# A change to a kernel

A Trainium2 kernel in raw Bass. Each change is traced through the code before it is run; then its result is given, and at the end why.

## The inputs

From the reference program:

~~~python
kernel_name = 'mk_conv_seq_d2_conv_nhwc384_r4_8acd6d'
~~~

The reference program's inputs, by name, type and shape:

~~~text
x: float32 [16, 16, 16, 96]
L0_conv_n1_g: float32 [96]
L0_conv_n1_b: float32 [96]
L0_conv_w_in: float32 [96, 192]
L0_conv_b_in: float32 [192]
L0_conv_k_conv: float32 [3, 3, 1, 192]
L0_conv_on_g: float32 [192]
L0_conv_on_b: float32 [192]
L0_conv_w_out: float32 [192, 96]
L0_conv_b_out: float32 [96]
L0_conv_n2_g: float32 [96]
L0_conv_n2_b: float32 [96]
L0_conv_w1: float32 [96, 384]
L0_conv_b1: float32 [384]
L0_conv_w2: float32 [384, 96]
L0_conv_b2: float32 [96]
L1_conv_norm1_scale: float32 [96]
L1_conv_norm1_bias: float32 [96]
L1_conv_Wu: float32 [96, 96]
L1_conv_bu: float32 [96]
L1_conv_Wg: float32 [96, 96]
L1_conv_bg: float32 [96]
L1_conv_A: float32 [96, 96]
L1_conv_norm2_scale: float32 [96]
L1_conv_norm2_bias: float32 [96]
L1_conv_mlp_w1: float32 [96, 384]
L1_conv_mlp_b1: float32 [384]
L1_conv_mlp_w2: float32 [384, 96]
L1_conv_mlp_b2: float32 [96]
~~~

## The kernel

This version passes the check below. Parts that the changes do not touch are left out, as marked.

~~~python
from contextlib import ExitStack
import concourse.bass as bass
from concourse import mybir
F32 = mybir.dt.float32
F32R = mybir.dt.float32r
ALU = mybir.AluOpType
ACT = mybir.ActivationFunctionType
IMAGES, SIDE, D = 16, 16, 96
INNER, HIDDEN, STEPS = 2 * D, 4 * D, 8
DECAY, GAIN = 0.6, 0.4
P = 128
TOKENS = SIDE * SIDE
TILES = IMAGES // 2
TILE = 2 * TOKENS
CHUNKS = TILE // P
HB = INNER - P
HJ = HIDDEN // P
ROW = SIDE + 2
IMG = (SIDE + 1) * ROW
BANK = 512
AT_A = BANK - IMG
AT_B = ROW + 2
# ... lines 23 to 25 left out
HALF_STEPS = 2 * (STEPS - 1)
WARM_TAIL = (1, 3)
T_BANK = 0
# ... lines 29 to 35 stand in the diff
COLS = (["n1_g", "n1_b", "b_inA", "b_inB"] + [f"kA{t}" for t in range(9)] + [f"kB{t}" for t in range(9)]
        + ["on_gA", "on_gB", "on_bA", "on_bB", "n2_g", "n2_b", "b1_0", "b1_1", "b1_2",
# ... lines 38 to 44 stand in the diff
def peeled(i, k):
    return isinstance(i, int) and i == k
def is_last(t):
    return peeled(t, TILES - 1)
def wait(engine, sem, count):
    if not isinstance(count, int) or count > 0:
        engine.wait_ge(sem, count)
def build(nc, x, cols_d, rows_d, w0_d, w1_d, mix_d, ident_d, out):
    x_d = x.rearrange("(t i p) f -> t p i f", i=2, p=P)
    out_d = out.rearrange("(t i p) f -> t p i f", i=2, p=P)
    with ExitStack() as ctx:
        def sb(name, cols, dt=F32, rows=P):
            return ctx.enter_context(nc.sbuf_tensor(name, [rows, cols], dt))
        def sem(name):
            return ctx.enter_context(nc.semaphore(name))
        pA = ctx.enter_context(nc.psum_tensor("pA", [P, 2 * BANK], F32))
        pM = ctx.enter_context(nc.psum_tensor("pM", [P, 2 * BANK], F32))
        bank = {b: ctx.enter_context(nc.psum_tensor(f"bank{b}", [P, 512], F32)) for b in (0, 1, 4, 5)}
        bank[2], bank[3] = pA[:, 0:BANK], pA[:, BANK:2 * BANK]
        bank[6], bank[7] = pM[:, 0:BANK], pM[:, BANK:2 * BANK]
        pB = bank[1]
# ... lines 66 to 69 left out
        mix = sb("mix", 2 * TOKENS)
        ident = sb("ident", P)
        ones = sb("ones", P)
        onbA, onbB = sb("onbA", P), sb("onbB", P)
# ... lines 74 to 79 stand in the diff
            ("wi_l", 384), ("w1_l", 384), ("m1_l", 384), ("ug_l", 2 * D)))
        woA_f, woB_f = sb("woA_f", D), sb("woB_f", D)
        woA, woBB = sb("woA", D), sb("woBB", 2 * D)
# ... lines 83 to 88 left out
        def col(name, n=P):
            k = COLS.index(name)
            return cols[0:n, k:k + 1]
        x_all = sb("x_all", TILES * CHUNKS * D)
        st1, var1, rs1 = sb("st1", 12), sb("var1", 4), sb("rs1", 4)
# ... lines 94 to 98 left out
        xn1, xn2, xn3, xn4 = (sb(f"xn{k}", CHUNKS * D) for k in (1, 2, 3, 4))
        xc1, xc2 = (sb(f"xc{k}", TILE) for k in (1, 2))
        xh1, xh2, xh3, xh4 = (sb(f"xh{k}", TILE, F32R) for k in (1, 2, 3, 4))
        xl1, xl2, xl3, xl4 = (sb(f"xl{k}", TILE, F32R) for k in (1, 2, 3, 4))
        cA = [sb(f"cA{k}", (2 * SIDE + 1) * SIDE) for k in range(2)]
        cB = [sb(f"cB{k}", TOKENS) for k in range(2)]
        local = sb("local", 2 * 2 * INNER)
        mixed = sb("mixed", 2 * 2 * INNER)
        mcA, mcB = sb("mcA", TILE), sb("mcB", TOKENS)
        xb, x2 = sb("xb", CHUNKS * D), sb("x2", CHUNKS * D)
# ... lines 109 to 112 left out
        x4, x4b, y = sb("x4", CHUNKS * D), sb("x4b", CHUNKS * D), sb("y", CHUNKS * D)
        hid1 = sb("hid1", HJ * TILE)
        s = {n: sem(n) for n in (
# ... lines 116 to 122 stand in the diff
            "bn2_step", "var2_ready", "ln2_step", "xn2_ready", "x2b_ready", "tr2_done", "x2_split", "x2_lo",
            "hid_psum", "gelu_done", "w2_done", "x3_ready",
            "bn3_step", "var3_ready", "ln3_step", "xn3_ready", "tr3_done", "x3_split", "x3_lo", "gu_psum",
# ... lines 126 to 129 left out
        def x_tile(t):
            return x_all[:, bass.ts(t, CHUNKS * D)]
        def x_landed(t):
            return s[("x_even_loaded", "x_odd_loaded")[t % 2]], 16 * (t // 2) + 16
        def half(h):
            return slice(h * TOKENS, (h + 1) * TOKENS)
        def rec(k, h):
            return bank[REC_BANK[2 * h + k % 2]][0:D, 0:TOKENS]
        def run(engine, body0, body1, turn, head=lambda i: None):
# ... lines 139 to 164 left out
        def scan_order(v):
            return v[0:D, :].rearrange("c (i p a) -> c i a p", i=2, a=2)
        def scan_psum():
            return bank[0][0:D, :].rearrange("c (i a p) -> c i a p", i=2, a=2)
        def p_home(c):
            return pM if c == 1 else pA
        def conv_count(c, k, grp):
            return k if c == 0 else 16 * c - 8 + 2 * k - 1 + grp
        def tap_views(c, k):
            dy, dx = TAPS[k]
            atA, atB = AT_A + dy * ROW + dx, AT_B + dy * ROW + dx
            shifted = (p_home(c)[:, atA:atA + (2 * SIDE + 1) * ROW], pB[:, atB:atB + SIDE * ROW])
# ... lines 177 to 182 stand in the diff
        def _(sp):
            def load_x(t):
# ... lines 185 to 205 left out
        def _(pool):
# ... lines 207 to 214 left out
            for k, (row, op) in enumerate(((xh1, ALU.mult), (xl1, ALU.subtract))):
# ... lines 216 to 219 left out
            def split_low(lo, v, hi):
                return pool.tensor_tensor(lo[0:D, :], v[0:D, :], hi[0:D, :].bitcast(F32), ALU.subtract)
            def inverse_std(rs, var, step):
                pool.tensor_tensor(rs[:, :], var[:, :], power[:, :], ALU.pow).then_inc(step, 1)
            def minus_mean(ng, st, step):
                pool.tensor_tensor(ng[:, :], st[:, 1:12:3], minus[:, :], ALU.mult).then_inc(step, 1)
            def normalize(xn, v, ng, rs, ready):
                for k in range(CHUNKS):
                    pool.tensor_scalar(xn[:, k * D:(k + 1) * D], v[:, k * D:(k + 1) * D], ng[:, k:k + 1],
                                       rs[:, k:k + 1], ALU.add, ALU.mult).then_inc(ready, 1)
            def add_row(res, v, row, ready):
                pool.tensor_tensor(res.rearrange("p (k c) -> p k c", c=D),
                                   v.rearrange("p (k c) -> p k c", c=D),
                                   row.unsqueeze(1).broadcast_to([P, CHUNKS, D]), ALU.add).then_inc(ready, 1)
# ... lines 234 to 242 stand in the diff
                for lhs, name in ((lhs_ug, "s3"), (lhs_m1, "s4")):
                    pool.tensor_scalar(lhs[0:D, :], ident[0:D, 0:D], -1.0 / D, col(name, D), ALU.add, ALU.mult)\
                        .then_inc(s["lhs1_ready"], 1)
            def setup_w1_low():
                pool.wait_ge(s["w1_high"], 2)
                pool.tensor_tensor(w1_l[0:D, :], w1_f[0:D, :], w1_h[0:D, :].bitcast(F32), ALU.subtract)\
                    .then_inc(s["w1_low"], 1)
            def setup_w_out():
                pool.wait_ge(s["wo_copied"], WO_COPIES)
                pool.wait_ge(s["rows_loaded"], 16)
                pool.tensor_tensor(brow[:, :], brow_p[:, :], rows[:, 0:D], ALU.add).then_inc(s["brow_ready"], 1)
                pool.wait_ge(s["onb_ready"], 4)
                for k, (res, v, lo, hi) in enumerate(((woA, woA_f, 0, P), (woB0, woB_f, 0, HB),
                                                      (woB1, woB_f, HB, P))):
                    wait(pool, s["wo_ready"], k)
                    pool.tensor_tensor(res[lo:hi, :], v[lo:hi, :], wo_mean[lo:hi, :], ALU.add)\
                        .then_inc(s["wo_ready"], 1)
                pool.wait_ge(s["wo_ready"], 3)
            def setup2():
                for count, low, v, high in ((3, ug_l, ug_f, ug_h), (4, m1_l, m1_f, m1_h)):
                    pool.wait_ge(s["prep_high"], count)
                    pool.tensor_tensor(low[0:D, :], v[0:D, :], high[0:D, :].bitcast(F32), ALU.subtract)\
                        .then_inc(s["prep_low"], 1)
            def body0(i):
                n, f, c, m, g = i + 2, i + 1, i, i - 1, i - 2
                def ln1_std():
                    pool.wait_ge(s["var1_ready"], n + 1)
                    wait(pool, s["xn1_ready"], 4 * n)
                    inverse_std(rs1, var1, s["ln1_step"])
                if peeled(i, 1):
                    ln1_std()
                if tile_known(f) and not peeled(f, 0):
# ... lines 275 to 280 stand in the diff
                    split_low(xl2, xc2, xh2).then_inc(s["x2_lo"], 1)
                if tile_known(g):
                    add_row(x_tile(g), x2[:, :], rows[:, D:2 * D], s["x2b_ready"])
                if tile_known(n) and not peeled(i, 1):
# ... lines 285 to 291 stand in the diff
                    if peeled(i, 1):
                        setup_w1_low()
# ... lines 294 to 344 left out
        def _(act):
            act.dma_start(cols[:, :], cols_d).then_inc(s["cols_loaded"], 16)
            act.dma_start(ident[:, :], ident_d).then_inc(s["ident_loaded"], 16)
            def split_high(xc, xh, src, done):
                act.activation(xc, src, ACT.Copy).then_inc(done, 1)
                act.activation(xh, src, ACT.Copy).then_inc(done, 1)
            def w0s(name, n=P):
                return w0[0:n, W0[name][0]:W0[name][1]]
# ... lines 353 to 361 stand in the diff
                for res, name in ((onbA, "on_bA"), (onbB, "on_bB")):
                    act.activation(res[:, :], ones[:, :], ACT.Copy, scale=col(name)).then_inc(s["onb_ready"], 1)
                act.wait_ge(s["w0_loaded"], 16)
                for res, w, name in ((woA_f, "w_outA", "on_gA"), (woB_f, "w_outB", "on_gB")):
                    act.activation(res[:, :], w0s(w), ACT.Copy, scale=col(name)).then_inc(s["onb_ready"], 1)
            def setup_w1():
                act.wait_ge(s["w0_rest_loaded"], 16)
                act.activation(w1_f[0:D, :], w0s("w1", D), ACT.Copy, scale=col("n2_g", D)).then_inc(s["w1_high"], 1)
                act.wait_ge(s["w1_high"], 1)
                act.activation(w1_h[0:D, :], w1_f[0:D, :], ACT.Copy).then_inc(s["w1_high"], 1)
            def setup_w_out():
                act.wait_ge(s["wo_psum"], 1)
                act.activation(brow_p[:, :], bank[0][:, P:P + D], ACT.Copy).then_inc(s["wo_copied"], 1)
                act.activation(wo_mean[:, :], bank[0][:, P + D:P + 2 * D], ACT.Copy, scale=-1.0 / INNER)\
                   .then_inc(s["wo_copied"], 1)
                for j in range(HJ):
                    act.activation(B[f"b1_{j}"], bank[0][:, j:j + 1], ACT.Identity, bias=col(f"b1_{j}"))\
                       .then_inc(s["wo_copied"], 1)
            def setup1():
                act.wait_ge(s["w1_loaded"], 16)
                act.activation(a_half[0:D, :], w1[0:D, W1["A"][0]:W1["A"][1]], ACT.Copy, scale=0.5)\
                   .then_inc(s["l1_copied"], 1)
                act.wait_ge(s["l1_psum"], 1)
                for k, name in enumerate(("u", "g")):
                    act.activation(B[name][0:D], bank[6][0:D, 2 * D + k:2 * D + k + 1], ACT.Identity,
                                   bias=col(f"b{name}", D)).then_inc(s["l1_copied"], 1)
                for j in range(HJ):
                    act.activation(B[f"m1_{j}"], bank[6][:, 2 * D + 2 + j:2 * D + 3 + j], ACT.Identity,
                                   bias=col(f"m1_{j}")).then_inc(s["l1_copied"], 1)
                act.activation(ug_f[0:D, :], bank[6][0:D, 0:2 * D], ACT.Copy).then_inc(s["l1_copied"], 1)
            def setup_m1():
                act.wait_ge(s["l1_psum"], 2)
                act.activation(m1_f[0:D, :], bank[7][0:D, 0:384], ACT.Copy).then_inc(s["l1_copied"], 1)
            def setup2():
                act.wait_ge(s["l1_copied"], L1_COPIES)
                for name, source, scale in (("u_neg_half", "u", -0.5), ("g_half", "g", 0.5)):
                    act.activation(B[name][0:D], B[source][0:D], ACT.Copy, scale=scale)\
                       .then_inc(s["prep_high"], 1)
                act.activation(ug_h[0:D, :], ug_f[0:D, :], ACT.Copy).then_inc(s["prep_high"], 1)
                act.activation(m1_h[0:D, :], m1_f[0:D, :], ACT.Copy).then_inc(s["prep_high"], 1)
# ... lines 402 to 408 left out
            def split3(f):
                if tile_known(f):
# ... lines 411 to 413 left out
                    act.activation(xh3[0:D, :], bank[T_BANK][0:D, :], ACT.Copy).then_inc(s["x3_split"], 1)
            def normalize1(n):
                if not tile_known(n):
                    return
                act.wait_ge(s["ln1_step"], n + 1)
# ... lines 419 to 425 stand in the diff
                if not tile_known(f):
# ... lines 427 to 432 stand in the diff
                           .then_inc(s["tap0_done"], 1)
                        continue
                    wait(act, s["cT_done"], 2 * (f - 2) + 1 + grp)
                    act.activation(acc, src, ACT.Copy, scale=col(("kA0", "kB0")[grp]))\
                       .then_inc(s["tap0_done"], 1)
            def body0(i):
                n, f, m, g = i + 2, i + 1, i - 1, i - 2
                if tile_known(m):
                    for k in range(2):
# ... lines 442 to 444 left out
                        act.activation(local[:, k * 384:(k + 1) * 384], bank[4 + k][:, 0:384],
                                       ACT.Copy).then_inc(s["local_ready"], 1)
# ... lines 447 to 459 stand in the diff
                elif tile_known(f):
                    split1()
# ... lines 462 to 464 left out
                def split2():
# ... lines 466 to 468 left out
                    split_high(xc2[0:D, :], xh2[0:D, :], ln2_bank(g)[0:D, :], s["x2_split"])
                if tile_known(g) and not mix_first(g):
                    split2()
                if tile_known(m):
                    wait(act, s["mtr_done"], m)
                    wait(act, s["varm_ready"], m)
                    for a in range(2):
                        act.wait_ge(s["mix_done"], 2 * m + a + 1)
                        act.activation(mixed[:, a * 384:(a + 1) * 384], bank[4 + a][:, 0:384],
                                       ACT.Copy).then_inc(s["mixed_ready"], 1)
# ... lines 479 to 482 left out
                if tile_known(m):
                    act.wait_ge(s["mtr_done"], m + 1)
                    wait(act, s["wout_done"], m)
                    act.activation(mcA[:, :], bank[4][:, :], ACT.Copy).then_inc(s["mc_ready"], 1)
# ... lines 487 to 494 stand in the diff
                    setup2()
                if peeled(i, TILES):
# ... lines 497 to 500 left out
                if peeled(i, -2):
                    setup_diag()
                if not peeled(i, 0) and not first_w_in:
# ... lines 504 to 512 stand in the diff
                    first_taps(f)
                if peeled(i, TILES - 1):
                    normalize3(0)
            def evac_gu(c):
                if tile_known(c):
# ... lines 518 to 520 left out
                    act.activation(th[c % 2][0:D, :], bank[g_bank][0:D, :], ACT.Tanh, bias=B["g_half"][0:D],
                                   scale=0.5).then_inc(s["gu_ready"], 1)
                    act.wait_ge(s["gu_psum"], 2 * c + 2)
                    act.activation(nu[c % 2][0:D, :], bank[u_bank][0:D, :], ACT.Identity,
                                   bias=B["u_neg_half"][0:D], scale=-0.5).then_inc(s["gu_ready"], 1)
            def scale_rows(xn, v, rs, ready):
                for k in range(CHUNKS):
                    act.activation(xn[:, k * D:(k + 1) * D], v[:, k * D:(k + 1) * D], ACT.Copy,
                                   scale=rs[:, k:k + 1]).then_inc(ready, 1)
# ... lines 530 to 544 left out
            def body1(i):
# ... lines 546 to 564 left out
                if tile_known(m):
# ... lines 566 to 568 left out
                    act.activation(xh4[0:D, :], bank[T_BANK][0:D, :], ACT.Copy).then_inc(s["x4_split"], 1)
# ... lines 570 to 572 left out
        def _(dve):
            def pairs(v):
                return [v[:, 2 * a * D:2 * (a + 1) * D].rearrange("p (j c) -> p c j", j=2) for a in range(2)]
            def stats(st, var, sources, width, eps, step, ready, t, between=lambda a: None):
# ... lines 577 to 579 left out
                dve.wait_ge(step, 2 * t + 2)
                between(1)
                dve.tensor_scalar(var[:, :], st[:, 2:12:3], 1.0 / width, eps, ALU.mult, ALU.add).then_inc(ready, 1)
# ... lines 583 to 588 stand in the diff
                dve.tensor_scalar(lhs_w[0:D, 0:D], ident[0:D, 0:D], -1.0 / D, col("n1_g", D),
                                  ALU.add, ALU.mult).then_inc(s["lhs_ready"], 1)
                dve.tensor_copy(lhs_w[0:D, D:D + 1], col("n1_b", D)).then_inc(s["lhs_ready"], 1)
# ... lines 592 to 606 stand in the diff
                dve.tensor_tensor(x_tile(e), psum[:, 0:384], x_tile(e), ALU.add).then_inc(s["x3_ready"], 1)
            def ln3_stats(n, between=lambda h: None):
                dve.wait_ge(s["x3_ready"], n + 1)
                wait(dve, s["ln3_step"], n)
                stats(st3, var3, pairs(x_tile(n)), D, EPS1, s["bn3_step"], s["var3_ready"], n, between)
            def ln3_low(f):
                if tile_known(f):
                    dve.wait_ge(s["x3_split"], f + 1)
                    wait(dve, s["gu_psum"], 2 * f)
                    dve.tensor_tensor(xl3[0:D, :], bank[T_BANK][0:D, :], xh3[0:D, :].bitcast(F32), ALU.subtract)\
                       .then_inc(s["x3_lo"], 1)
            def ln4_low(m):
                if tile_known(m):
                    dve.wait_ge(s["x4_split"], m + 1)
                    wait(dve, s["hid1_psum"], 3 * m)
                    dve.tensor_tensor(xl4[0:D, :], bank[T_BANK][0:D, :], xh4[0:D, :].bitcast(F32), ALU.subtract)\
# ... lines 623 to 628 left out
            def body0(i):
                n, c, m, e = i + 2, i, i - 1, i - 3
                def tap(k, groups=(0, 1)):
                    if not tile_known(c):
                        return
                    for grp in groups:
# ... lines 635 to 640 stand in the diff
                            dve.wait_ge(s["conv_step"], conv_count(c, k - 1, grp))
                        dve.scalar_tensor_tensor(out=acc, in0=src, scalar=col(f"k{'AB'[grp]}{k}"), in1=acc,
                                                 op0=ALU.mult, op1=ALU.add).then_inc(s["conv_step"], 1)
                if peeled(i, -2):
                    setup_p()
                if peeled(i, -1):
                    setup_lhs()
                def ln1_stats(between=lambda grp: None):
# ... lines 649 to 660 stand in the diff
                    residual3(e, bank[7])
                if peeled(i, TILES):
                    ln3_low(0)
                tap(4)
                if peeled(i, 0):
                    ln1_stats()
                tap(5)
# ... lines 668 to 676 left out
                tap(6)
                mixed_stats(1)
                tap(7, [0])
                if tile_known(m):
                    dve.wait_ge(s["bnm_step"], 2 * m + 2)
                    dve.tensor_scalar(varm[:, :], stm[:, 2:12:3], 1.0 / INNER, EPS0, ALU.mult, ALU.add)\
                       .then_inc(s["varm_ready"], 1)
                tap(7, [1])
                tap(8)
                if peeled(i, TILES):
                    first_h(0)
                if tile_known(m):
                    dve.wait_ge(s["xb_ready"], m + 1)
                    dve.wait_ge(s["lnm_step"], m + 1)
# ... lines 691 to 693 left out
                    for k in range(CHUNKS):
                        at = 2 * (k % 2) + k // 2
                        dve.scalar_tensor_tensor(out=x2[:, k * D:(k + 1) * D], in0=w_out_bank(m)[:, k * D:(k + 1) * D],
                                                 scalar=rsm[:, at:at + 1], in1=xb[:, k * D:(k + 1) * D],
                                                 op0=ALU.mult, op1=ALU.add).then_inc(s["x2_ready"], 1)
# ... lines 699 to 710 left out
            def first_h(c):
                dve.wait_ge(s["gu_ready"], 2 * c + 2)
                wait(dve, s["h8_ready"], 2 * (c - 1))
                dve.scalar_tensor_tensor(out=hs[c % 2][0:D, :], in0=th[c % 2][0:D, :], scalar=-1.0,
                                         in1=nu[c % 2][0:D, :], op0=ALU.add, op1=ALU.mult).then_inc(s["q_ready"], 1)
# ... lines 716 to 731 left out
            def body1(i):
# ... lines 733 to 735 left out
                if tile_known(m):
# ... lines 737 to 739 left out
                    dve.tensor_tensor(x4[:, :], bank[T_BANK][:, 0:384], x_tile(m), ALU.add)\
# ... lines 741 to 745 left out
                else:
                    step(c, 0)
# ... lines 748 to 756 stand in the diff
                if tile_known(g):
                    dve.wait_ge(s["x4b_ready"], g + 1)
                    wait(dve, s["y_stored"], 16 * g)
                    dve.wait_ge(s["m2_done"], g + 1)
                    dve.tensor_tensor(y[:, :], bank[V_BANK][:, 0:384], x4b[:, :], ALU.add)\
# ... lines 762 to 769 left out
        def _(pe):
            def wc0(name, lo=0, hi=None, n=P):
                a, b = W0[name]
                return w0[0:n, a + lo:b if hi is None else a + hi]
            def wc1(name, lo=0, hi=None, n=P):
                a, b = W1[name]
                return w1[0:n, a + lo:b if hi is None else a + hi]
            def setup_w_in():
                pe.wait_ge(s["w_in_loaded"], 16)
                pe.wait_ge(s["lhs_ready"], 4)
                pe.matmul(bank[5][0:D + 1, 0:384], lhs_w[0:D, :], wc0("w_in", n=D), start=True, stop=True)
                pe.matmul(bank[5][0:D + 1, 0:P], lhs_bA[:, :], ident[:, :], start=False, stop=True,
                          skip_group_check=True)
                pe.matmul(bank[5][0:D + 1, P:P + HB], lhs_bB[0:HB, :], ident[0:HB, 0:HB], start=False, stop=True,
                          skip_group_check=True)
                pe.matmul(bank[5][0:D + 1, 3 * P - HB:3 * P], lhs_bB[0:HB, :], ident[0:HB, 0:HB], start=False,
                          stop=True, skip_group_check=True).then_inc(s["lhs_psum"], 1)
            def keep_warm(count):
                pe.wait_ge(s["ones_set"], 1)
                moving = ones[:, :].unsqueeze(1).broadcast_to([P, 2, P])
# ... lines 790 to 802 stand in the diff
                                     start=k == 0, stop=k == 8)
                    if k == 8:
                        last.then_inc(s["first_b_psum"], 1)
            def setup_w_out():
                pe.wait_ge(s["x1_split"], 4)
# ... lines 808 to 810 left out
                for j in range(HJ):
                    pe.matmul(bank[0][:, j:j + 1], wc0("w1", j * P, (j + 1) * P, D), col("n2_b", D),
# ... lines 813 to 818 left out
            def setup1():
                pe.wait_ge(s["w1_loaded"], 16)
                pe.wait_ge(s["conv_step"], conv_count(1, 8, 0))
                pe.wait_ge(s["lhs1_ready"], 2)
                pe.matmul(bank[6][0:D, 2 * D:2 * D + 1], wc1("Wu", n=D), col("c3", D), start=True, stop=True)
                pe.matmul(bank[6][0:D, 2 * D + 1:2 * D + 2], wc1("Wg", n=D), col("c3", D), start=True, stop=True)
                for j in range(HJ):
                    pe.matmul(bank[6][:, 2 * D + 2 + j:2 * D + 3 + j], wc1("m1", j * P, (j + 1) * P, D),
                              col("c4", D), start=True, stop=True)
                pe.matmul(bank[6][0:D, 0:2 * D], lhs_ug[0:D, :], w1[0:D, 0:2 * D], start=True, stop=True)\
                  .then_inc(s["l1_psum"], 1)
# ... lines 830 to 839 stand in the diff
                pe.matmul(dst, wh, xh, start=first, stop=False)
                pe.matmul(dst, wh, xl, start=False, stop=False)
                return pe.matmul(dst, wl, xh, start=False, stop=last)
            def mlp1(g, j, psum):
# ... lines 844 to 847 left out
                w = slice(P * j, P * (j + 1))
                three_passes(psum[:, :], w1_h[0:D, w], w1_l[0:D, w], xh2[0:D, :], xl2[0:D, :])\
                    .then_inc(s["hid_psum"], 1)
            def mlp2(e, j, psum):
                pe.wait_ge(s["gelu_done"], 3 * e + max(j + 1, 2))
                for k in range(CHUNKS):
                    last = pe.matmul(psum[:, k * D:(k + 1) * D],
# ... lines 855 to 857 left out
                if j == HJ - 1:
                    last.then_inc(s["w2_done"], 1)
# ... lines 860 to 868 left out
            def gu(f, k):
                if k == 0:
                    pe.wait_ge(s["x3_lo"], f + 1)
                    if peeled(f, 0):
                        pe.wait_ge(s["prep_high"], L1_HIGH)
                        pe.wait_ge(s["prep_low"], 2)
                        pe.wait_ge(s["conv_step"], conv_count(TILES - 1, 8, 1))
# ... lines 876 to 878 left out
            def ln2_transposes(g):
                pe.wait_ge(s["xn2_ready"], 4 * g + 4)
                pe.wait_ge(s["x2_ready"], 4 * g + 4)
                if g < TILES - 2:
                    pe.wait_ge(s["x1_split"], 2 * min(g + 3, TILES - 1) + 2)
                elif g == TILES - 2:
                    pe.wait_ge(s["conv_step"], conv_count(TILES - 1, 8, 1))
                transposes(ln2_bank(g), xn2, s["tr2_done"])
            def rec_step(c, k):
                if tile_known(c):
                    if peeled(c, 0) and k == 0:
                        pe.wait_ge(s["mc_ready"], 2 * TILES)
                    for h in range(2):
                        pe.wait_ge(s["q_ready"], QS * c + max(2 * k + h, 1))
                        pe.matmul(step_bank(k, h), a_half[0:D, :], moved(c, k)[0:D, half(h)],
                                  start=k not in (1, 3), stop=True, skip_group_check=True)\
                          .then_inc(s["step_done"], 1)
            passes = ((wi_h, xh1), (wi_l, xh1), (wi_h, xl1))
# ... lines 897 to 908 stand in the diff
                for n, (w, x_) in enumerate(passes):
                    w_in_wait(f, n)
                    for im in range(2):
                        last = pe.matmul(image(p_home(f), AT_A + im * IMG), w[0:D + 1, 0:P],
                                         x_[0:D + 1, im * TOKENS:(im + 1) * TOKENS],
                                         start=n == 0, stop=n == 2)
                last.then_inc(s["p_psum"], 1)
            def w_in_b(f):
                if f == 1:
                    pe.wait_ge(s["tap0_done"], 2)
                elif f > 1:
                    pe.wait_ge(s["conv_step"], conv_count(f - 1, 8, 1))
                for im in range(2):
                    for n, (w, x_) in enumerate(passes):
                        last = pe.matmul(image(pB, AT_B), w[0:D + 1, P * (im + 1):P * (im + 2)],
                                         x_[0:D + 1, im * TOKENS:(im + 1) * TOKENS],
                                         start=im == 0 and n == 0, stop=im == 1 and n == 2)
                last.then_inc(s["p_psum"], 1)
            def body0(i):
                f, m, g, e = i + 1, i - 1, i - 2, i - 3
                if peeled(i, -2):
                    keep_warm(WARM_UP)
                if tile_known(e):
                    mlp2(e, 0, bank[7])
                if tile_known(m):
                    wait(pe, s["mc_ready"], 2 * m)
                    for grp, parts in enumerate((((0, cA[m % 2], 0), (2, cA[m % 2], 2 * P + SIDE)),
                                                 ((1, cB[m % 2], 0),))):
                        if peeled(m, 0):
                            pe.wait_ge(s["first_b_ready"], 1)
                        if not peeled(m, 0) or grp == 0:
                            pe.wait_ge(s["conv_step"], conv_count(m, 8, grp))
                        for k in range(2):
                            for part, acc, at in parts:
                                last = pe.transpose(bank[4 + k][:, part * P:(part + 1) * P],
                                                    acc[:, at + k * P:at + (k + 1) * P], ident[:, :])
                        last.then_inc(s["cT_done"], 1)
# ... lines 946 to 965 stand in the diff
                    ln1_transposes()
                if peeled(i, 2):
# ... lines 968 to 976 left out
                if tile_known(m):
# ... lines 978 to 980 left out
                    for a in range(2):
                        for k in range(2):
                            last = pe.matmul(bank[4 + a][:, 0:384],
                                             mix[:, k * TOKENS + a * P:k * TOKENS + (a + 1) * P],
                                             local[:, k * 384:(k + 1) * 384], start=(k == 0), stop=(k == 1))
                        last.then_inc(s["mix_done"], 1)
# ... lines 987 to 993 left out
                if tile_known(m):
                    pe.wait_ge(s["mixed_ready"], 2 * m + 2)
                    for im in range(2):
                        for a in range(2):
                            src = mixed[:, a * 384 + 2 * P * im:a * 384 + 2 * P * im + P]
                            k = 2 * im + a
                            pe.transpose(bank[4][:, k * P:(k + 1) * P], src, ident[:, :])
                    for a in range(2):
                        last = pe.transpose(bank[5][:, a * P:(a + 1) * P], mixed[:, a * 384 + P:a * 384 + 2 * P],
                                            ident[:, :])
                    last.then_inc(s["mtr_done"], 1)
# ... lines 1005 to 1010 left out
                if tile_known(m):
                    pe.wait_ge(s["mc_ready"], 2 * m + 1)
                    if peeled(m, 0):
                        pe.wait_ge(s["wo_ready"], 3)
                        pe.wait_ge(s["x1_split"], 6)
                    wait(pe, s["x2_split"], 2 * m)
                    for k in range(CHUNKS):
# ... lines 1018 to 1020 left out
                    for a in range(2):
                        pair = w_out_bank(m)[:, 0:384].rearrange("p (i a c) -> p a i c", i=2, a=2)[:, a]
                        last = pe.matmul(pair, mcB[:, a * P:(a + 1) * P], woBB[:, :], start=False, stop=True,
                                         skip_group_check=True)
                    last.then_inc(s["wout_done"], 1)
                if mix_first(g):
                    if peeled(g, 0):
                        pe.wait_ge(s["w1_high"], 2)
                        pe.wait_ge(s["w1_low"], 1)
                        pe.wait_ge(s["l1_copied"], L1_COPIES)
                    mlp1(g, 0, bank[6])
                    wait(pe, s["x3_ready"], g)
                    mlp1(g, 1, bank[7])
# ... lines 1034 to 1040 stand in the diff
                last = TILES - 1
                rec_step(0, 0)
                mlp2(last - 1, 0, bank[7])
                rec_step(0, 1)
                mlp2(last - 1, 1, bank[7])
# ... lines 1046 to 1048 left out
                ln2_transposes(last)
                rec_step(0, 4)
                mlp2(last - 1, 2, bank[7])
                rec_step(0, 5)
                pe.wait_ge(s["x3_ready"], last)
# ... lines 1054 to 1063 left out
            def body1(i):
# ... lines 1065 to 1079 left out
                def m2(j):
                    if peeled(c, 1):
                        mlp2(TILES - 1, j, bank[V_BANK])
                    if tile_known(g):
                        pe.wait_ge(s["gelu1_done"], 3 * g + j + 1)
                        for k in range(CHUNKS):
                            last = pe.matmul(bank[V_BANK][:, k * D:(k + 1) * D],
# ... lines 1087 to 1089 left out
                        if j == HJ - 1:
                            last.then_inc(s["m2_done"], 1)
# ... lines 1092 to 1094 left out
                if tile_known(m):
                    wait(pe, s["x4_lo"], m)
                    for k in range(CHUNKS):
                        if k % 2 == 0:
                            pe.wait_ge(s["h8_ready"], 2 * m + 1 + k // 2)
                        last = pe.transpose(bank[T_BANK][:, k * D:(k + 1) * D], h8[0:D, k * P:(k + 1) * P],
                                            ident[0:D, 0:D])
                    last.then_inc(s["trh_done"], 1)
# ... lines 1103 to 1130 left out
def kernel(**inputs):
# ... lines 1132 to 1146 left out
    taps = a["L0_conv_k_conv"].reshape(9, INNER)
# ... lines 1148 to 1180 left out
~~~

## The check

Each version is built for the chip and then run in the instruction-level simulator with its race detector on. The run must end, and the outputs must be finite and agree with the reference within bounds. A version can fail by a data race, a semaphore race, a deadlock, NaN or inf, wrong values, a read of memory that it has not written, or a refusal by the build. The simulator fills memory that was never written with NaN and refuses most reads of bytes that still belong to an earlier tile.

## Change 1, to the kernel above

~~~diff
--- before.py
+++ after.py
@@ -29,7 +29,7 @@
 V_BANK = 6
 M1_BANK = (V_BANK, 7, 1)
 REC_BANK = (4, 2, 5, 3)
-P_BANKS = 5
+P_BANKS = 6
 WO_COPIES = 5
 L1_COPIES = 8
 L1_HIGH = 4
@@ -38,7 +38,7 @@
            "s3", "c3", "bu", "bg", "s4", "c4", "m1_0", "m1_1", "m1_2"])
 W0 = {"w_in": (0, 384), "w_outA": (384, 480), "w_outB": (480, 576), "w1": (576, 960), "w2": (960, 1248)}
 W0_EARLY = 576
-WARM_UP, ACT_DIAGS = 5, 3
+WARM_UP, DIAGS = 4, 3
 W1 = {"Wu": (0, 96), "Wg": (96, 192), "A": (192, 288), "m1": (288, 672), "m2": (672, 960)}
 def tile_known(t):
     return not isinstance(t, int) or 0 <= t < TILES
@@ -74,6 +74,7 @@
         p_first, diag = sb("p_first", AT_B + IMG + ROW + 2), sb("diag", 9 * P)
         w1_f, m1_f, ug_f = sb("w1_f", 384), sb("m1_f", 384), sb("ug_f", 2 * D)
         lhs_w, lhs_bA, lhs_bB = sb("lhs_w", D + 1), sb("lhs_bA", D + 1), sb("lhs_bB", D + 1)
+        wi_f = sb("wi_f", 384)
         wi_h, w1_h, m1_h, ug_h = (sb(n, c, F32R) for n, c in (
             ("wi_h", 384), ("w1_h", 384), ("m1_h", 384), ("ug_h", 2 * D)))
         wi_l, w1_l, m1_l, ug_l = (sb(n, c, F32R) for n, c in (
@@ -116,7 +117,8 @@
             "cols_loaded", "ident_loaded", "w_in_loaded", "rows_loaded", "w0_loaded", "w0_rest_loaded", "mix_loaded",
             "w1_loaded", "ones_set", "pads_zero", "x_rows_set", "p_zero", "lhs_ready", "lhs_psum", "wi_ready",
             "onb_ready", "wo_psum", "wo_copied", "wo_ready", "brow_ready", "w1_high", "w1_low",
-            "lhs1_ready", "diag_act", "diag_pool", "first_b_psum", "first_b_ready", "l1_psum", "l1_copied", "prep_high", "prep_low",
+            "trx_first", "p_first_psum", "tap0_first", "conv_first",
+            "lhs1_ready", "diag_act", "diag_dve", "diag_pool", "first_b_psum", "first_b_ready", "l1_psum", "l1_copied", "prep_high", "prep_low",
             "x_even_loaded", "x_odd_loaded", "bn1_step", "var1_ready", "ln1_step", "xn1_ready", "trx_done", "x1_split", "x1_lo",
             "p_psum", "tap0_done", "conv_step", "cT_done", "local_ready", "mix_done", "mixed_ready",
             "bnm_step", "varm_ready", "lnm_step", "mtr_done", "mc_ready", "wout_done", "xb_ready", "x2_ready",
@@ -177,6 +179,12 @@
             return [(acc[c % 2][:, :].rearrange("c (r w) -> c r w", w=SIDE),
                      src.rearrange("c (r w) -> c r w", w=ROW)[:, :, 0:SIDE])
                     for acc, src in zip((cA, cB), shifted)]
+        def first_views(k, h):
+            acc, src = tap_views(0, k)[0]
+            rows_ = (slice(0, SIDE), slice(SIDE, 2 * SIDE + 1))[h]
+            return acc[:, rows_], src[:, rows_]
+        def first_image(h):
+            return bank[(0, 4)[h]][0:D, 0:TOKENS].rearrange("c (a p) -> c a p", a=2)
         def image(p, at):
             return p[:, at:at + SIDE * ROW].rearrange("c (r w) -> c r w", w=ROW)[:, :, 0:SIDE]
         @block.sync
@@ -234,9 +242,15 @@
             def setup_diag():
                 pool.wait_ge(s["cols_loaded"], 16)
                 pool.wait_ge(s["ident_loaded"], 16)
-                for k in range(ACT_DIAGS, 9):
+                for k in range(2 * DIAGS, 9):
                     pool.tensor_scalar(diag[:, k * P:(k + 1) * P], ident[:, :], col(f"kB{k}"), None, ALU.mult)\
                         .then_inc(s["diag_pool"], 1)
+            def setup_wi_low():
+                pool.wait_ge(s["wi_ready"], 2)
+                pool.wait_ge(s["diag_pool"], 9 - 2 * DIAGS)
+                pool.tensor_tensor(wi_l[0:D + 1, :], wi_f[0:D + 1, :], wi_h[0:D + 1, :].bitcast(F32), ALU.subtract)\
+                    .then_inc(s["wi_ready"], 1)
+                pool.wait_ge(s["wi_ready"], 3)
             def setup_lhs1():
                 pool.wait_ge(s["cols_loaded"], 16)
                 pool.wait_ge(s["ident_loaded"], 16)
@@ -275,6 +289,8 @@
                     pool.wait_ge(s["x1_split"], 2 * f + 2)
                     wait(pool, s["p_psum"], 2 * f)
                     split_low(xl1, xc1, xh1).then_inc(s["x1_lo"], 1)
+                if peeled(i, 0):
+                    setup_lhs1()
                 if tile_known(g):
                     pool.wait_ge(s["x2_split"], 2 * g + 2)
                     wait(pool, s["hid_psum"], 3 * g)
@@ -285,7 +301,7 @@
                     ln1_std()
                 if peeled(i, -1):
                     setup_diag()
-                    setup_lhs1()
+                    setup_wi_low()
                 if tile_known(m):
                     pool.wait_ge(s["varm_ready"], m + 1)
                     inverse_std(rsm, varm, s["lnm_step"])
@@ -353,9 +369,12 @@
             def setup_diag():
                 act.wait_ge(s["cols_loaded"], 16)
                 act.wait_ge(s["ident_loaded"], 16)
-                for k in range(ACT_DIAGS):
+                for k in range(DIAGS):
                     act.activation(diag[:, k * P:(k + 1) * P], ident[:, :], ACT.Copy, scale=col(f"kB{k}"))\
                        .then_inc(s["diag_act"], 1)
+            def setup_wi_high():
+                act.wait_ge(s["wi_ready"], 1)
+                act.activation(wi_h[0:D + 1, :], wi_f[0:D + 1, :], ACT.Copy).then_inc(s["wi_ready"], 1)
             def setup_on():
                 act.wait_ge(s["cols_loaded"], 16)
                 act.wait_ge(s["ones_set"], 1)
@@ -419,7 +438,7 @@
                 act.wait_ge(*x_landed(n))
                 wait(act, s["trx_done"], n)
                 xt = x_tile(n)
-                for k in range(CHUNKS):
+                for k in range(2 if peeled(n, 0) else CHUNKS):
                     act.activation(xn1[:, k * D:(k + 1) * D], xt[:, k * D:(k + 1) * D], ACT.Copy,
                                    scale=rs1[:, k:k + 1]).then_inc(s["xn1_ready"], 1)
             def first_taps(f, groups=(0, 1)):
@@ -427,6 +446,12 @@
                     return
                 for grp in groups:
                     acc, src = tap_views(f, 0)[grp]
+                    if peeled(f, 0) and grp == 0:
+                        for h, psum, done in ((0, "p_first_psum", "tap0_first"), (1, "p_psum", "tap0_done")):
+                            acc, src = first_views(0, h)
+                            act.wait_ge(s[psum], 1)
+                            act.activation(acc, src, ACT.Copy, scale=col("kA0")).then_inc(s[done], 1)
+                        continue
                     act.wait_ge(s["p_psum"], 2 * f + 1 + grp)
                     if peeled(f, 0) and grp == 1:
                         act.activation(p_first[:, :], pB[:, 0:p_first.shape[1]], ACT.Copy)\
@@ -447,13 +472,16 @@
                 if peeled(i, TILES):
                     split3(0)
                 def split1():
+                    if peeled(f, 0):
+                        for h, moved_in in ((0, "trx_first"), (1, "trx_done")):
+                            act.wait_ge(s[moved_in], 1)
+                            act.activation(xc1[0:D, half(h)].rearrange("c (p a) -> c a p", a=2), first_image(h),
+                                           ACT.Copy).then_inc(s["x1_split"], 1)
+                        return
                     act.wait_ge(s["trx_done"], f + 1)
-                    wait(act, s["x1_lo"], f)
+                    wait(act, s["x1_lo"], f - 1)
                     wait(act, s["p_psum"], 2 * f)
-                    if peeled(f, 0):
-                        act.activation(scan_order(xh1), scan_psum(), ACT.Copy).then_inc(s["x1_split"], 2)
-                    else:
-                        split_high(scan_order(xc1), scan_order(xh1), scan_psum(), s["x1_split"])
+                    split_high(scan_order(xc1), scan_order(xh1), scan_psum(), s["x1_split"])
                 if peeled(i, 1):
                     normalize1(2)
                     setup_w_out()
@@ -487,8 +515,11 @@
                     act.activation(mcB[:, :], bank[5][:, 0:TOKENS], ACT.Copy).then_inc(s["mc_ready"], 1)
                 first_w_in = peeled(i, -1)
                 if first_w_in:
+                    first_taps(f)
                     normalize1(n)
-                    first_taps(f)
+                    setup_wi_high()
+                if peeled(i, 0):
+                    setup_on()
                 if peeled(i, 1):
                     setup_w1()
                 if peeled(i, 3):
@@ -504,9 +535,7 @@
                     normalize1(n)
                 if tile_known(g) and not is_last(g):
                     gelu0(g, (6, 7, 6), (2,))
-                if first_w_in:
-                    setup_on()
-                else:
+                if not first_w_in:
                     if peeled(i, 0):
                         act.wait_ge(s["first_b_psum"], 1)
                         act.activation(cB[0][:, :], bank[4][:, 0:TOKENS], ACT.Copy).then_inc(s["first_b_ready"], 1)
@@ -583,6 +612,7 @@
             def setup_p():
                 for p in (bank[2], bank[3], pB, bank[6], bank[7]):
                     dve.memset(p[:, :], 0.0).then_inc(s["p_zero"], 1)
+                dve.memset(xc1[D:D + 1, :], 1.0).then_inc(s["p_zero"], 1)
             def setup_lhs():
                 dve.wait_ge(s["cols_loaded"], 16)
                 dve.wait_ge(s["ident_loaded"], 16)
@@ -592,15 +622,24 @@
                 dve.wait_ge(s["pads_zero"], 2)
                 dve.tensor_copy(lhs_bA[:, D:D + 1], col("b_inA")).then_inc(s["lhs_ready"], 1)
                 dve.tensor_copy(lhs_bB[:, D:D + 1], col("b_inB")).then_inc(s["lhs_ready"], 1)
+            def setup_diag():
+                for k in range(DIAGS, 2 * DIAGS):
+                    dve.tensor_scalar(diag[:, k * P:(k + 1) * P], ident[:, :], col(f"kB{k}"), None, ALU.mult)\
+                       .then_inc(s["diag_dve"], 1)
+            def first_normalize():
+                dve.wait_ge(s["ln1_step"], 1)
+                for k in (2, 3):
+                    dve.tensor_scalar(xn1[:, k * D:(k + 1) * D], x_all[:, k * D:(k + 1) * D], rs1[:, k:k + 1], None,
+                                      ALU.mult).then_inc(s["xn1_ready"], 1)
             def setup_w_in():
                 dve.wait_ge(s["lhs_psum"], 1)
-                dve.tensor_copy(wi_h[0:D + 1, :], bank[5][0:D + 1, 0:384]).then_inc(s["wi_ready"], 1)
-                dve.wait_ge(s["wi_ready"], 1)
-                dve.tensor_tensor(wi_l[0:D + 1, :], bank[5][0:D + 1, 0:384],
-                                  wi_h[0:D + 1, :].bitcast(F32), ALU.subtract).then_inc(s["wi_ready"], 1)
-                dve.wait_ge(s["x1_split"], 2)
-                dve.tensor_tensor(scan_order(xl1), scan_psum(), scan_order(xh1).bitcast(F32), ALU.subtract)\
-                   .then_inc(s["x1_lo"], 1)
+                dve.tensor_copy(wi_f[0:D + 1, :], bank[5][0:D + 1, 0:384]).then_inc(s["wi_ready"], 1)
+            def first_tap1():
+                for h, ready, done in ((0, "tap0_first", "conv_first"), (1, "tap0_done", "conv_step")):
+                    acc, src = first_views(1, h)
+                    dve.wait_ge(s[ready], 1)
+                    dve.scalar_tensor_tensor(out=acc, in0=src, scalar=col("kA1"), in1=acc,
+                                             op0=ALU.mult, op1=ALU.add).then_inc(s[done], 1)
             def residual3(e, psum):
                 dve.wait_ge(s["x2b_ready"], e + 1)
                 dve.wait_ge(s["w2_done"], e + 1)
@@ -635,6 +674,8 @@
                         if peeled(c, 0) and grp == 1:
                             continue
                         acc, src = tap_views(c, k)[grp]
+                        if peeled(c, 0) and k == 2:
+                            dve.wait_ge(s["conv_first"], 1)
                         if k == 1:
                             dve.wait_ge(s["tap0_done"], 2 * c + 1 + grp)
                         else:
@@ -649,12 +690,17 @@
                     dve.wait_ge(*x_landed(n))
                     wait(dve, s["ln1_step"], n)
                     stats(st1, var1, pairs(x_tile(n)), D, EPS0, s["bn1_step"], s["var1_ready"], n, between)
-                if tile_known(n) and not peeled(i, 0):
+                if peeled(i, -1):
+                    setup_diag()
+                    first_normalize()
+                    setup_w_in()
+                    ln1_stats()
+                elif peeled(i, 0):
+                    first_tap1()
+                elif tile_known(n):
                     ln1_stats(lambda grp: tap(1, [grp]))
                 else:
                     tap(1)
-                if peeled(i, -1):
-                    setup_w_in()
                 tap(2)
                 tap(3)
                 if tile_known(e):
@@ -748,9 +794,9 @@
                 step(c, 1)
                 step(c, 2)
                 step(c, 3)
+                ln3_low(f)
                 if tile_known(n):
                     ln3_stats(n)
-                ln3_low(f)
                 step(c, 4)
                 if peeled(c, 1):
                     residual3(TILES - 1, bank[V_BANK])
@@ -790,13 +836,10 @@
                 for _ in range(count):
                     pe.matmul(bank[4][:, 0:2 * P].rearrange("p (k c) -> p k c", c=P), ones[:, :], moving,
                               start=True, stop=True)
-            def first_conv_b():
+            def first_conv_b(taps):
                 pe.wait_ge(s["tap0_done"], 2)
-                for k in range(9):
-                    if k < ACT_DIAGS:
-                        pe.wait_ge(s["diag_act"], k + 1)
-                    else:
-                        pe.wait_ge(s["diag_pool"], k + 1 - ACT_DIAGS)
+                for k in taps:
+                    pe.wait_ge(s[("diag_act", "diag_dve", "diag_pool")[k // DIAGS]], k % DIAGS + 1)
                     dy, dx = TAPS[k]
                     last = pe.matmul(bank[4][:, 0:TOKENS].rearrange("c (r w) -> c r w", w=SIDE),
                                      diag[:, k * P:(k + 1) * P], image(p_first, AT_B + dy * ROW + dx),
@@ -830,10 +873,8 @@
             def setup2():
                 pe.matmul(bank[7][0:D, 0:384], lhs_m1[0:D, :], wc1("m1", n=D), start=True, stop=True)\
                   .then_inc(s["l1_psum"], 1)
-            def transposes(dst, src, done, by_chunk=None):
+            def transposes(dst, src, done):
                 for k in range(CHUNKS):
-                    if by_chunk is not None:
-                        pe.wait_ge(by_chunk, k + 1)
                     last = pe.transpose(dst[0:D, k * P:(k + 1) * P], src[:, k * D:(k + 1) * D], ident[:, :])
                 last.then_inc(done, 1)
             def three_passes(dst, wh, wl, xh, xl, first=True, last=True):
@@ -897,12 +938,22 @@
             def w_in_wait(f, n):
                 if n == 0:
                     pe.wait_ge(s["x1_split"], 2 * f + 2)
-                    if f == 0:
-                        pe.wait_ge(s["wi_ready"], 2)
+                    if f == 1:
+                        pe.wait_ge(s["wi_ready"], 3)
                         pe.wait_ge(s["x_rows_set"], 2)
-                        pe.wait_ge(s["p_zero"], P_BANKS)
                 if n == 2:
-                    pe.wait_ge(s["x1_lo"], f + 1)
+                    pe.wait_ge(s["x1_lo"], f)
+            def first_w_in():
+                pe.wait_ge(s["wi_ready"], 1)
+                pe.wait_ge(s["p_zero"], P_BANKS)
+                for h in range(2):
+                    pe.wait_ge(s["x1_split"], h + 1)
+                    pe.matmul(image(p_home(0), AT_A + h * IMG), wi_f[0:D + 1, 0:P], xc1[0:D + 1, half(h)],
+                              start=True, stop=True).then_inc(s[("p_first_psum", "p_psum")[h]], 1)
+                for h in range(2):
+                    last = pe.matmul(image(pB, AT_B), wi_f[0:D + 1, P * (h + 1):P * (h + 2)], xc1[0:D + 1, half(h)],
+                                     start=h == 0, stop=h == 1)
+                last.then_inc(s["p_psum"], 1)
             def w_in_a(f):
                 if f >= 2:
                     pe.wait_ge(s["conv_step"], conv_count(0 if f == 2 else f - 1, 8, 0))
@@ -946,20 +997,24 @@
                 if peeled(i, -1):
                     setup_w_in()
                 def ln1_transposes():
-                    if not peeled(f, 0):
-                        pe.wait_ge(s["xn1_ready"], 4 * f + 4)
-                    if peeled(f, 1):
-                        pe.wait_ge(s["x1_lo"], 1)
+                    pe.wait_ge(s["xn1_ready"], 4 * f + 4)
                     if peeled(f, 2):
                         pe.wait_ge(s["wo_copied"], WO_COPIES)
                     wait(pe, s["x1_split"], 2 * f)
                     wait(pe, s["x2_ready"], 4 * m)
-                    if peeled(i, -1):
+                    if peeled(f, 0):
                         pe.wait_ge(s["ident_loaded"], 16)
-                    transposes(bank[0], xn1, s["trx_done"], s["xn1_ready"] if peeled(f, 0) else None)
+                        for k in range(CHUNKS):
+                            last = pe.transpose(bank[(0, 4)[k // 2]][0:D, (k % 2) * P:(k % 2 + 1) * P],
+                                                xn1[:, k * D:(k + 1) * D], ident[:, :])
+                            if k % 2 == 1:
+                                last.then_inc(s[("trx_first", "trx_done")[k // 2]], 1)
+                    else:
+                        transposes(bank[0], xn1, s["trx_done"])
                 if peeled(i, 0):
+                    first_conv_b(range(DIAGS))
                     ln1_transposes()
-                    first_conv_b()
+                    first_conv_b(range(DIAGS, 9))
                 elif peeled(i, 1):
                     setup_w_out()
                 elif tile_known(f):
@@ -1034,7 +1089,9 @@
                 if mlp1_now:
                     pe.wait_ge(s["gelu_done"], 3 * g + 1)
                     mlp1(g, 2, bank[6])
-                if tile_known(f):
+                if peeled(f, 0):
+                    first_w_in()
+                elif tile_known(f):
                     w_in_a(f)
                     w_in_b(f)
             def turn():
~~~

### Trace

1. Hunks in diff order.
- Constants: `P_BANKS` 5→6, `WARM_UP` 5→4, `ACT_DIAGS`→`DIAGS`=3.
- New SBUF buffer `wi_f` (384 fp32 columns). New semaphores `trx_first`, `p_first_psum`, `tap0_first`, `conv_first`, `diag_dve`.
- New views `first_views`, `first_image` (banks 0 and 4).
- Pool: diagonals 6..8, `setup_wi_low`, `setup_lhs1` moved to i=0.
- ACT: diagonals 0..2, `setup_wi_high`, a two-chunk `normalize1(0)`, split tap 0, split `xc1` copies, `setup_on` moved to i=0.
- DVE: ones row in `xc1`, diagonals 3..5, `first_normalize`, `wi_f` copy, `first_tap1`, `ln3_low` moved before `ln3_stats`.
- PE: `first_conv_b` in two parts, `first_w_in` in fp32, transposes of tile 0 over banks 0 and 4, changed `x1_lo`/`wi_ready` counts.

2. `xn1_ready` for tile 0. ACT adds 2 (k=0,1), DVE adds 2 (k=2,3). PE waits `4 * f + 4` = 4 and Pool's `ln1_std` for n=1 waits 4. The next increments come from `normalize1(1)`, which waits `ln1_step` 2, and Pool gives that only after seeing 4. So 4 can be met only by the intended increments. DVE reads `rs1` after `ln1_step` 1. It had already waited for x tile 0 in its i=-2 stats. Pool rewrites `rs1` only after 4.

3. Who writes `wi_f` and the rows of `xc1`? DVE copies bank 5 rows 0..96 to `wi_f` after `lhs_psum`. `xc1` rows 0..95 come from ACT, and row 96 from `dve.memset(xc1[D:D+1, :], 1.0)`, the sixth `p_zero`. PE waits `wi_ready` 1, `p_zero` 6 and `x1_split` 1, then 2. Every byte of the K=97 fp32 operands is written. Start partition 96 is a quadrant boundary.

4. Column order. The old view sends source (i a p) to i*256 + p*2 + a. In the new one, chunk k goes to bank (0,4)[k//2], column (k%2)*128, so i=k//2 and a=k%2. `xc1[half(h)]` viewed as "(p a) -> a p" is the same mapping.

5. PSUM placement. IMG=17*18=306 and AT_A=206. Image 0 occupies columns 206..491 (bank 2); image 1 begins at 512 (bank 3). Each gets its own `start=True`. The pB pair uses start at h=0 and accumulates at h=1, as before. Pad columns keep the memset zeros, since `start` clears bits, not data.

6. Split tap 0. For h=0 the rows are 0..15. The largest column is AT_A + 16*18 + 1 + 15 = 510 at dy=1, still bank 2. So ACT reads bank 2 while PE writes bank 3: no write conflict. For h=1, `p_psum` 1 follows both image matmuls. `cA[0]` rows 0..15 and 16..32 are disjoint.

7. `first_tap1` h=0 waits `tap0_first` 1 and reads bank 2. ACT's h=1 read starts at row 16+dy: row 15 for dy=-1, or columns 494 on for dy=0, so it can touch bank 2 as well. Does anything order the two? No printed wait does. Both are reads of PSUM. The Trainium skill's PSUM page says that two engines reading one bank and quadrant together collide on silicon. As a data race on bytes there is none, since neither writes. Whether the check's detector counts read against read is not visible. This stays an open risk.

8. DVE step counts for tile 0. h=0 adds `conv_first`, h=1 adds `conv_step` 1. Tap 2 waits `conv_first` 1 and `conv_count(0,1,0)` = 1. Taps 2..8 bring `conv_step` to 8, which matches `conv_count(0,8,0)`. Tap 1 is issued once, because i=0 takes the `elif`.

9. `x1_lo` renumbering. Tile 0 gives none, so tile f ends at f. `split1` waits f-1 and `w_in_wait` waits f. For f=1, overwriting `xc1` is guarded by `p_psum` 2, which follows all of tile 0's matmuls. For f=2, `x1_lo` 1 and `p_psum` 4 cover `xc1`, `xh1` and `xl1`. `x1_split` still gains 2 per tile, so PE's later wait for 6 keeps its meaning.

10. Removed waits. `x1_lo` 1 before tile 1's transposes guarded DVE's read of bank 0; that read is gone. ACT's read is closed by `x1_split` 2. `x_rows_set` and the low weights move to f=1, the first use of `xh1`, `xl1`, `wi_h` and `wi_l`. `wi_ready` 3 is reached in the chain DVE 1, ACT 2, Pool 3, each waiting for its predecessor.

11. Bank 4. Warm-up matmuls, tile 0 transposes and `first_conv_b` are PE work in order. The skill's TensorE page says matmuls complete in program order. ACT's read of bank 4 is complete at `x1_split` 2, seen by PE before the convolution. Between taps 2 and 3, PE transposes into bank 0, which cannot clear bank 4's bits. Diagonal waits give act 1..3, dve 1..3, pool 1..3, matching three writers of three each.

12. Deadlock at i=-1. DVE does lhs, diagonals, its normalize half, the bank 5 copy, then stats of tile 1. PE does w_in setup, transposes after 4, then `first_w_in`. ACT does split, taps, `normalize1(1)`, `wi_h`. Pool does the tile 1 std after `var1_ready` 2, diagonals, then `wi_l` after `wi_ready` 2. Each wait points to work already reachable, so there is no cycle. At i=0 `setup_on` needs only loads, and PE's `setup_w_out`, which uses its results, comes at i=1. `setup_lhs1` at i=0 precedes its user `setup1`, whose conv wait is for tile 1.

13. `ln3_low(f)` before `ln3_stats(n)`. It needs `x3_split` f+1. If n is later than f, the statistics for f came a turn earlier. A cycle would need ACT to wait for n's normalisation before splitting f. ACT's body1 lines are left out, so that stays unproved.

14. Space: `wi_f` adds 1536 bytes per partition, small growth. ACT's local name `first_w_in` and PE's function are in separate bodies.

15. Weighing. No wrong count, unwritten byte or write race follows from the printed lines. The riskiest new write/read pair is ACT's early read of image 0 beside PE's write of image 1, closed by `p_first_psum` and the bank boundary at column 512. Left over are the read/read overlap in bank 2 and the unseen ACT order in body1. The forecast is a pass, with a bank conflict as the main alternative.

Verdict before the run: it passes the check (chance of passing: 71 in 100).

### Result

The version failed with a data race.

~~~text
PsumBankConflict: PSUM bank conflict (core 0): Activation READ(pA) and the earlier DVE READ(pA) both use PSUM bank 0, partitions 0-31, and nothing orders them: the earlier instruction is DVE instruction #23 and engine Activation is only synchronized with DVE instructions through #19.
Prior Instruction I-1112 : DVE TensorScalarPtr wait:S[tap0_first]>=1 out=[dt.float32@cA0_set:[[528, 128], [1, 256]]] in=[dt.float32@pA_set+188:[[1024, 128], [18, 16], [1, 16]], dt.float32@cols_set+5:[[40, 128], [1, 1]], dt.float32@cA0_set:[[528, 128], [1, 256]]] op0=AluOpType.mult reverse0=False op1=AluOpType.add reverse1=False apply_transpose=False is_tensor_scalar_addr=False is_scalar_tensor_tensor=True is_tensor_tensor_scan=False negate_second_output=False  update:S[conv_first]++1
Current Instruction I-449 : ACT Activation wait:S[p_psum]>=1 out=[dt.float32@cA0_set+256:[[528, 128], [1, 272]]] in=[dt.float32@pA_set+475:[[1024, 128], [18, 17], [1, 16]], 0, dt.float32@cols_set+4:[[40, 128], [1, 1]], 0] func=ActivationFunctionType.Copy  update:S[tap0_done]++1
~~~

## Trying a fix

Step 7 found it: Activation I-449, the `h=1` tap 0 from column 475, and DVE I-1112, `first_tap1` at `h=0` from column 188, share `pA`'s bank 0, kernel bank 2. A repair must make ACT's second read wait for `conv_first` 1.

~~~diff
--- before.py
+++ after.py
@@ -451,4 +451,5 @@
                             acc, src = first_views(0, h)
                             act.wait_ge(s[psum], 1)
+                            wait(act, s["conv_first"], h)
                             act.activation(acc, src, ACT.Copy, scale=col("kA0")).then_inc(s[done], 1)
                         continue
~~~

For `h=0` the helper emits no wait; for `h=1` ACT waits for `conv_first` 1, so DVE's read has finished. DVE's second half already waits for `tap0_done` 1. The new risk is a cycle: before `conv_first`, DVE needs tile 1's statistics, which wait for `ln1_step` 1, and `tap0_first`; ACT has passed both by then. No count changes. Left-out lines and the earlier `ln3_low` remain the likelier source of a second fault. Chance of passing: 85 in 100.

The patched version passed the check.

The pass confirms that the wait for `conv_first` 1 closes the reported pair and makes no deadlock; the patched version was not run on a chip, and no hunk was tested alone. The patch cures the fault. It gives up ACT's second half beside DVE's tile 1 statistics, which DVE issues before `first_tap1`. Letting DVE's first half await `tap0_done` 1 instead would leave ACT's two copies unheld by DVE. That also orders the pair, so the try's "must" is too strong; it was not run.

## Why change 1 failed

The deciding rule, in the result and on the Trainium skill's PSUM page, is that two engines may not use one bank and quadrant unordered, reads included. The original kernel was safe here because its group A tap 0 was one ACT instruction, whose `tap0_done` DVE awaited. A chip would be harmed whenever the reads overlap in time: the page reports `PSUM_COLLISION` and mostly wrong data for colliding readers.

The trace in hindsight. Step 7 found the pair and then left it as an open risk: "As a data race on bytes there is none, since neither writes", with the detector's view called "not visible". The check's text does not name PSUM bank conflicts, but the PSUM page that the step itself cites counts reads against reads, and the missing order was already established from printed waits.

The offset 475 in the message puts tap 0 at dy=-1, dx=-1: rows 16 and 17 read columns 475..490 and 493..508, and row 18 starts at column 511. DVE's half of tap 1 reads columns 188 to 473 of the same bank.

Step 6 examined only read against write. Step 15 named a closed pair as the riskiest write/read pair and left the unordered reads as the main alternative to a pass. Step 12 is wrong in a detail when it says that `setup_on` "needs only loads": it also waits for `ones_set` 1, which PE's `keep_warm` already awaits at i=-2. The `conv_step` count of step 8 and the diagonal counts of step 11 hold on a recount. The message does not settle the body1 doubt of step 13; the patched version keeps that order and passes.

To carry over. When a convolution over PSUM is split so that ScalarE and VectorE work on different halves, compute the first and last column of each shifted tap view and the banks it covers. Unordered reads of one bank and quadrant by two engines are a fault even when their columns are disjoint.
